# A change to a kernel

A Trainium2 kernel in Tile. Each change is traced through the code before it is run; then its result is given, and at the end why.

## The inputs

From the reference program:

~~~python
kernel_name = 'mk_gnn_preln_d1_gnn_r8_08bc4e'
_drawn_inputs = setup_inputs
def setup_inputs(seed: int=0):
    np.random.seed(seed)
    _w = jnp.asarray
    def _rec_inputs():
        import jax
        import jax.numpy as jnp
        _gk = jax.random.key(seed)
        x = -0.0003713 + 1 * jax.random.normal(jax.random.fold_in(_gk, 1), (12500, 128), jnp.float32)
        _s = jax.random.randint(jax.random.fold_in(_gk, 2), (200000,), 0, 12500, jnp.int32)
        _d = jax.random.randint(jax.random.fold_in(_gk, 3), (200000,), 0, 12500, jnp.int32)
        _loop = jnp.arange(12500, dtype=jnp.int32)
        src = jnp.concatenate([_s, _d, _loop])
        dst = jnp.concatenate([_d, _s, _loop])
        _o = jnp.argsort(dst, stable=True)
        src = src[_o]
        dst = dst[_o]
        edge_attr_48 = -4.21973e-05 + 0.999841 * jax.random.normal(jax.random.fold_in(_gk, 12), (412500, 48), jnp.float32)
        return (x, src, dst, edge_attr_48)
    x, src, dst, edge_attr_48 = _rec_inputs()
    def _L0_gnn_setup():
        import jax, jax.numpy as jnp
        import numpy as np
        N_NODES = 12500
        N_EDGES = 200000
        NODE_DIM = 128
        EDGE_DIM = 48
        GLOBAL_DIM = 64
        N_GRAPHS = 64
        HIDDEN = 256
        key = jax.random.key(seed)
        ks = jax.random.split(key, 9)
        nodes = jax.random.normal(ks[0], (N_NODES, NODE_DIM), dtype=jnp.float32)
        edges = jax.random.normal(ks[1], (N_EDGES, EDGE_DIM), dtype=jnp.float32)
        edge_index = jax.random.randint(ks[2], (2, N_EDGES), 0, N_NODES, dtype=jnp.int64)
        batch = jnp.sort(jax.random.randint(ks[3], (N_NODES,), 0, N_GRAPHS, dtype=jnp.int64))
        graph_globals = jax.random.normal(ks[4], (N_GRAPHS, GLOBAL_DIM), dtype=jnp.float32)
        in_dim = NODE_DIM + EDGE_DIM + GLOBAL_DIM
        s1 = 1.0 / np.sqrt(in_dim)
        s2 = 1.0 / np.sqrt(HIDDEN)
        W1 = jax.random.uniform(ks[5], (in_dim, HIDDEN), minval=-s1, maxval=s1, dtype=jnp.float32)
        b1 = jax.random.uniform(ks[6], (HIDDEN,), minval=-s1, maxval=s1, dtype=jnp.float32)
        W2 = jax.random.uniform(ks[7], (HIDDEN, NODE_DIM), minval=-s2, maxval=s2, dtype=jnp.float32)
        b2 = jax.random.uniform(ks[8], (NODE_DIM,), minval=-s2, maxval=s2, dtype=jnp.float32)
        return {'nodes': nodes, 'edges': edges, 'edge_index': edge_index, 'batch': batch, 'graph_globals': graph_globals, 'W1': W1, 'b1': b1, 'W2': W2, 'b2': b2}
    _L0_gnn_all = _L0_gnn_setup()
    _L0_gnn_in = {k: v for k, v in _L0_gnn_all.items() if k in ('graph_globals', 'W1', 'b1', 'W2', 'b2')}
    del _L0_gnn_all
    return {'x': x, 'src': src, 'dst': dst, 'edge_attr_48': edge_attr_48, 'L0_gnn_graph_globals': _L0_gnn_in['graph_globals'], 'L0_gnn_W1': _L0_gnn_in['W1'], 'L0_gnn_b1': _L0_gnn_in['b1'], 'L0_gnn_W2': _L0_gnn_in['W2'], 'L0_gnn_b2': _L0_gnn_in['b2']}
def setup_inputs(seed=0):
    import zlib
    import numpy as np
    out = dict(_drawn_inputs(seed))
    spreads = {}
    factors = {'L0_gnn_b1': 4.149}
    for name, (base, spread) in spreads.items():
        noise = np.random.default_rng([zlib.crc32(name.encode()), seed]).standard_normal(out[name].shape)
        drawn = base * np.exp(spread * noise) if base else spread * noise
        out[name] = jnp.asarray(drawn.astype(out[name].dtype))
    for name, factor in factors.items():
        out[name] = (out[name] * factor).astype(out[name].dtype)
    return out
~~~

## The kernel

This version passes the check below. Parts that the changes do not touch are left out, as marked.

~~~python
from contextlib import ExitStack
from itertools import groupby
import concourse.bass as bass
import concourse.tile as tile
from concourse import mybir
from concourse.bass import ds
from concourse._compat import with_exitstack
from concourse.masks import make_identity
F32 = mybir.dt.float32
I32 = mybir.dt.int32
AF = mybir.ActivationFunctionType
OP = mybir.AluOpType
# ... lines 13 to 15 left out
P = 128
EPS = 1e-5
T = 6
CE = P * T
CG = 4
GE = CG * CE
GI = 11
IE = GI * GE
IN = 1024
BN = 512
R = 4
ZP = 64
# ... lines 28 to 30 left out
WIN = 186
# ... lines 32 to 35 left out
SLOTS = [(1, 6), (2, 7), (3, 8), (4, 9), (5,), (10, 11)]
NS = len(SLOTS)
HI = 64
# ... lines 39 to 41 left out
    for bank, lo, hi in ((0, 0, BN), (1, BN, 2 * BN), (0, 2 * BN, 3 * BN)):
# ... lines 43 to 46 left out
class Flow:
    def __init__(self, nc, tc):
        self.nc, self.tc = nc, tc
        self.of = {"PE": nc.tensor, "ACT": nc.scalar, "DVE": nc.vector, "POOL": nc.gpsimd, "SP": nc.sync}
        self.seq = []
        self.at = None
    def op(self, eng, name, reads, writes, emit, dma=False, late=None, other=None):
        self.seq.append(dict(eng=eng, name=name, r=tuple(reads), w=tuple(writes), emit=emit, dma=dma, it=self.at, late=late or {}, other=other))
# ... lines 55 to 57 left out
    def order(self, loop):
        lo, hi = loop
        writer, readers, count = {}, {}, {}
        domain = lambda o: "D:" + o["name"] if o["dma"] else o["eng"]
        knows = {e: {} for e in self.of}
        self.body, self.ahead = {}, {e: {} for e in self.of}
        self.first = {}
        for n, o in enumerate(self.seq):
            o["n"] = n
            count[o["name"]] = count.get(o["name"], 0) + 1
            o["count"] = count[o["name"]]
            self.first.setdefault(o["name"], o)
        inside = lambda o: o["it"] is not None and lo <= o["it"] <= hi
        names = {o["name"] for o in self.seq if inside(o)}
# ... lines 72 to 77 stand in the diff
            deps = {}
            for k in o["r"] + o["w"]:
                if k in writer:
                    deps[writer[k]["n"]] = writer[k]
            for k in o["w"]:
                for d in readers.get(k, ()):
                    deps[d["n"]] = d
            o["waits"] = []
            if inside(o):
                for name, back in self.body.get(o["name"], []):
                    for d in self.at_name(name, o["it"] - back):
# ... lines 89 to 95 stand in the diff
                if not inside(o):
                    o["waits"].append(d)
                elif d["name"] in names:
                    self.body.setdefault(o["name"], []).append((d["name"], o["it"] - d["it"]))
                else:
                    self.ahead[e][d["name"]] = max(self.ahead[e].get(d["name"], 0), d["count"])
                learn(d)
            o["knew"] = dict(known)
# ... lines 104 to 110 left out
        waited |= {n for w in self.body.values() for n, _ in w} | {n for w in self.ahead.values() for n in w}
        made, self.sem, self.rank = {}, {}, {}
        for o in self.seq:
# ... lines 114 to 116 left out
            key = n if n in names or o["dma"] else o["eng"]
            if key not in made:
                made[key] = [self.tc.alloc_semaphore(key.replace(".", "_")), 0]
            self.sem[n] = made[key][0]
            made[key][1] += 1
            self.rank[n, o["count"]] = made[key][1]
        self.extra = {n: 0 for n in waited}
# ... lines 124 to 134 left out
    def unit(self, name):
        return 16 if self.first[name]["dma"] else 1
    def prepare(self, eng):
        for n, k in sorted(self.extra.items()):
            if k and self.first[n]["eng"] == eng:
                self.of[eng].sem_inc(self.sem[n], k * self.unit(n))
    def emit(self, o, waits, i, form=None):
        eng = self.of[o["eng"]]
        late = [(o["late"][n], s, v) for n, s, v in waits if n in o["late"]]
        waits = [(s, v) for n, s, v in waits if n not in o["late"]]
        alone = o["eng"] == "POOL" and not o["dma"]
        for s, v in waits[0 if alone else 1:]:
            eng.wait_ge(s, v)
# ... lines 148 to 152 left out
        if o["name"] in self.sem:
            made[-1].then_inc(self.sem[o["name"]], self.unit(o["name"]))
    def value(self, d):
        return (self.rank[d["name"], d["count"]] + self.extra[d["name"]]) * self.unit(d["name"])
    def straight(self, some):
        for o in some:
            self.emit(o, [(d["name"], self.sem[d["name"]], self.value(d)) for d in o["waits"]], o["it"])
    def run(self):
        lo, hi = self.loop
        nc = self.nc
        start = [o for o in self.seq if o["it"] is None or o["it"] < lo]
        body = [o for o in self.seq if o["it"] == lo]
        end = [o for o in self.seq if o["it"] is not None and o["it"] > hi]
        j = nc.tensor.alloc_register("turn")
        nc.tensor.reg_mov(j, 0)
        for e in self.of:
            self.prepare(e)
        self.straight([o for o in start if o["eng"] != "PE"])
        regs = {}
        for o in body:
            for n, back in self.body.get(o["name"], []):
                u = self.unit(n)
                key = (o["eng"], u, (self.at_lo[n] - lo - back + self.extra[n]) * u)
                if key not in regs:
# ... lines 177 to 185 stand in the diff
                u = self.unit(n)
                waits.append((n, self.sem[n], regs[(o["eng"], u, (self.at_lo[n] - lo - back + self.extra[n]) * u)]))
            self.emit(o, waits, i, form)
        def count(e):
            for (f, u, _), r in regs.items():
                if e == f:
                    self.of[e].reg_add(r, r, u)
        others = [e for e in self.of if e != "PE"]
        for e in others:
            ahead(e)
        until = {o["name"]: o["it"] for o in self.seq if o["it"] is not None and lo <= o["it"] <= hi}
        with nc.Fori(lo, hi + 1, 1, engines=[self.of[e].engine for e in others]) as i:
            for e in others:
                mine = [o for o in body if o["eng"] == e]
                for (until_, other), some in groupby(mine, lambda o: (until[o["name"]], tuple(sorted(o["other"] or {})))):
                    some = list(some)
                    with ExitStack() as last:
                        if other or until_ < hi:
                            last.enter_context(self.of[e].If(i < min(other, default=until_ + 1)))
                        for o in some:
                            repeat(o, i)
                    for k in other:
                        with self.of[e].If(i == k):
                            for o in some:
                                repeat(o, i, k)
                count(e)
        own = [o for o in body if o["eng"] == "PE"]
        pe = nc.tensor
        blocks = {}
        def part(name, over, come=True):
# ... lines 216 to 257 stand in the diff
    N, D = x.shape
    E, DE = edge_attr.shape
    G = graph_globals.shape[1]
    H = W1.shape[1]
    NCH = -(-E // CE)
    NFULL = E // CE
    TAIL = E - NFULL * CE
    TP = TAIL // T
    NB = -(-NCH // P)
    NH = H // P
    WA = 64
    with tc.tile_pool(name="any", bufs=1) as ap, tc.tile_pool(name="ps_any", bufs=1, space=PSUM) as pp:
        ident = ap.tile([P, P], F32, name="g_ident")
# ... lines 271 to 284 left out
        def block(c, rows):
            at = slice(c, c + rows) if isinstance(c, int) else ds(c, rows)
# ... lines 287 to 295 left out
            for t in range(T):
                pt = pp.tile([P, P], F32, name="g_pt")
# ... lines 298 to 303 left out
        full, rows = NFULL - b, NCH - b
# ... lines 305 to 313 left out
        def windows(ev, rv, c):
            lo, hi = [nc.values_load(row[0:1, c], min_val=0, max_val=N - 1,
# ... lines 316 to 319 left out
            with tc.For_i(lo, hi + 1, WA) as at:
                at = nc.s_assert_within(at, 0, N - 1, skip_runtime_bounds_check_because="at most hi")
# ... lines 322 to 338 left out
        w1h = ap.tile([D, H], F32, name="g_w1h")
        w1a = ap.tile([DE, H], F32, name="g_w1a")
        w1u = ap.tile([G, H], F32, name="g_w1u")
        w2 = ap.tile([P, NH, D], F32, name="g_w2")
        b1_sb = ap.tile([P, NH], F32, name="g_b1")
        u = ap.tile([G, 1], F32, name="g_u")
        b2_sb = ap.tile([P, D], F32, name="g_b2")
# ... lines 346 to 358 left out
        def rows_of(v, a, m):
            return (v[a:a + m] if isinstance(a, int) else v[ds(a, m)])
# ... lines 361 to 412 left out
):
    nc = tc.nc
    N, D = x.shape
    E, DE = edge_attr.shape
    G = graph_globals.shape[1]
    H = W1.shape[1]
    NH = H // P
    NIT = E // IE
    NCH = -(-E // CE)
    NFULL = E // CE
    TAIL = E - NFULL * CE
    TP = TAIL // T
    NG = -(-NCH // CG)
    NB = -(-NCH // P)
# ... lines 427 to 436 left out
    const = sbufs.enter_context(tc.tile_pool(name="const", bufs=1))
    psum = sbufs.enter_context(tc.tile_pool(name="psum", bufs=1, space=PSUM))
    def bank(name):
        return psum.tile([P, BN], F32, name=name)
    S = [bank("s0"), bank("s1")]
    agg = [bank("ax"), bank("ay")]
    pt = bank("pt")
    ph = [bank("ph0"), bank("ph1")]
    po = bank("po")
# ... lines 446 to 449 left out
    off = const.tile([P, (NIT + 1) * GI + 1], F32)
# ... lines 451 to 457 left out
    near, far_ = [[v for v in edge if v[3] == bk] for bk in (1, 0)]
    assert sum(v[2] for v in near) == sum(v[2] for v in far_) == WIN
    pln = const.tile([P, WIN], F32)
    plf = const.tile([P, WIN], F32)
    ssf = const.tile([P, 2, DE], F32)
    ss = [const.tile([P, len(p), DE], F32, name=f"ss{s}") for s, p in enumerate(SLOTS)]
    two = (("a", R), ("b", R))
    xt = [const.tile([P, r, D], F32, name=f"x{k}") for k, r in two]
    xn = [const.tile([P, r, D], F32, name=f"xn{k}") for k, r in two]
    hT = [const.tile([P, r, P], F32, name=f"ht{k}") for k, r in two]
    ag = [const.tile([P, r, n], F32, name=f"ag{k}") for k, r, n in (("s", R, P), ("r", R, RP))]
    hid = [const.tile([P, NH, R, n], F32, name=f"hid{k}") for k, n in (("a", P), ("b", P), ("r", ZP))]
# ... lines 470 to 473 left out
    RD = R * D
    hold = [const.tile([P, (NIT + 2) * RD], F32, name=f"hold{k}") for k in ("a", "b")]
    assert (NB + DF) * CE <= NIT * RD
    ssr = const.tile([P, 2, DE], F32)
    w1h = const.tile([D, H], F32)
    w1a = const.tile([P, H], F32)
    w1u = const.tile([G + 1, H], F32)
    w2 = const.tile([P, NH, D], F32)
    u = const.tile([G + 1, 1], F32)
    b2_sb = const.tile([P, D], F32)
    bias = const.tile([P, NH], F32)
    ident = const.tile([P, P], F32)
# ... lines 486 to 489 left out
    base = const.tile([P, NIT + 1, GI], F32)
    nmod_i = const.tile([P, 1], I32)
    nmod = const.tile([P, 1], F32)
    nofar = const.tile([P, 1], F32)
# ... lines 494 to 500 stand in the diff
    mf = [const.tile([P, P // CG], F32, name=f"mf{k}") for k in range(NB)]
    vv = const.tile([P, NB * P // CG], F32)
    wcol = const.tile([P, 1], F32)
    wmax = const.tile([1, 1], F32)
    f = Flow(nc, tc)
    op = f.op
    A, B, Z = 0, 1, 2
    def dma(eng, name, reads, writes, dst_ap, src_ap, other=None):
        def emit(i):
            with nc.allow_non_contiguous_dma(reason="small pieces"):
                return [f.of[eng].dma_start(dst_ap(i) if callable(dst_ap) else dst_ap, src_ap(i) if callable(src_ap) else src_ap)]
        op(eng, name, reads, writes, emit, dma=True, other=other)
    def load_dst(b, tail=False):
        rows = min(P, NCH - b * P)
        full = min(P, NFULL - b * P)
        d = di[b]
        k = f"di{b}"
        if not tail:
# ... lines 519 to 527 stand in the diff
        for k, g in enumerate(SLOTS[s]):
            if only not in (None, k):
                continue
            dma("SP", f"le{s}.{k}", [], [f"e{s}.{k}"], e[s][:, k * CG:(k + 1) * CG],
                lambda i, g=g: span(edge_attr, i, lambda i: (i + j) % NIT * IE + g * GE, GE).rearrange("(c p t) d -> p c (t d)", p=P, t=T))
    FULL = NFULL - (NIT * GI + 1) * CG
    def load_rest():
        at = (NIT * GI + 1) * GE
        dma("SP", "lez", [], ["e0.0", "e0.1"], e[0][:, :FULL], edge_attr[at:at + FULL * CE].rearrange("(c p t) d -> p c (t d)", p=P, t=T))
# ... lines 537 to 554 stand in the diff
        return rows, min(P // CG, NG - b * P // CG), b * P // CG
    def dst_1(b):
        rows, n, g0 = dst_shape(b)
        d = di[b]
        k = f"di{b}"
        src = [k] + ([k + "r", k + "s"] if b == NB - 1 else [])
        op("DVE", f"fc{b}", src, [f"fc{b}"], lambda i: [nc.vector.tensor_copy(fc[b][:rows], d[:rows, 0:1])])
        k = b % DF
        op("DVE", f"df{b}", src + [f"fc{b}"], [f"df{k}"], lambda i: [
            nc.vector.tensor_scalar(df[k][:rows], d[:rows], fc[b][:rows], (V - 1) / 2, OP.subtract, OP.subtract)])
        op("DVE", f"mf{b}", [f"fc{b}", "m4"], [f"mf{b}"], lambda i: [nc.vector.tensor_scalar(mf[b][:rows], m4[:rows], fc[b][:rows], None, OP.mult)])
    def dst_2(b):
        rows, n, g0 = dst_shape(b)
        ob, ok = agg[0], "of"
        op("PE", f"of{b}", [f"mf{b}", "aq"], [ok], lambda i: [
            nc.tensor.matmul(ob[:, g0:g0 + n], aq[:rows].rearrange("c k n -> c (k n)"), mf[b][:rows, :n], start=True, stop=True, skip_group_check=True)])
        dv = df[b % DF].rearrange("c (p t) -> c t p", t=T)
        rv = rel[:, :, b * P:b * P + rows]
        for t0 in range(0, T, 3):
            key, bk = (("PT", pt), ("PH0", ph[0]), ("PO", po))[(2 * b + t0 // 3) % 3]
            pv = bk[:, :3 * P].rearrange("p (t c) -> p t c", t=3)
            op("PE", f"td{b}.{t0}", [f"df{b % DF}", "ident"], [key],
               lambda i, t0=t0, pv=pv: [nc.tensor.transpose(pv[:, t, :rows], dv[:rows, t0 + t, :], ident[:rows, :rows]) for t in range(3)])
            op("ACT", f"cd{b}.{t0}", [key], [f"rel{b}.{t0}"], lambda i, t0=t0, pv=pv: [nc.scalar.copy(rv[:, t0:t0 + 3], pv[:, :, :rows])])
# ... lines 579 to 587 left out
        op("DVE", "fa", [f"rel{b}.{t0}" for b in range(NB) for t0 in (0, 3)], ["far"], lambda i: [nc.vector.tensor_reduce(
            far, rel[:, :, :NCH], AX.XY, OP.max, apply_absolute_value=True)])
    def verdict_0():
        v0 = NG - 1
        live = NV * (NCH - v0 * CG)
        vs = [f"vv{b}" for b in range(NB)]
        op("DVE", "w0", vs, ["worst1"], lambda i: [nc.vector.tensor_reduce(worst[:, 0:1], vv[:, :v0], AX.X, OP.max, apply_absolute_value=True)])
        op("DVE", "w1", vs, ["worst2"], lambda i: [nc.vector.tensor_reduce(worst[:live, 1:2], vv[:live, v0:NG], AX.X, OP.max, apply_absolute_value=True)])
        f.chain("DVE", "w2", ["worst1", "worst2"], ["worst"],
            lambda: nc.vector.tensor_reduce(worst[:, 2:3], worst[:, 0:2], AX.X, OP.max),
            lambda: nc.vector.tensor_scalar(worst[:, 2:3], worst[:, 2:3], -(WIN - V) / 2, None, OP.add))
    def verdict_1():
        farthest()
        f.chain("DVE", "wc", ["worst", "far"], ["wcol"],
            lambda: nc.vector.tensor_scalar(wcol, far, -(V - 1) / 2, None, OP.add),
            lambda: nc.vector.tensor_tensor(wcol, wcol, worst[:, 2:3], OP.max))
    def verdict_2():
        op("PE", "wt", ["wcol", "ident"], ["PO"], lambda i: [nc.tensor.transpose(po[:1, :P], wcol, ident)])
# ... lines 606 to 608 left out
    def cols(ap, i, a, n):
        return ap[:, ds(a(i), n)] if not isinstance(i, int) else ap[:, a(i):a(i) + n]
    def fetch(j):
        it = (f.at or 0) + j
        g0, g1 = it * GI + 1, min(NG, (it + 1) * GI + 1)
        m = GI * CG
        blocks = [b for b in range(NB) if b * P < g1 * CG and (b + 1) * P > g0 * CG]
        rv = rel_i.rearrange("p g (c t) -> p (g c) t", t=T)
        at = lambda i: ((i + j) * GI + 1) * CG
        op("DVE", "fr", ["relz"] + [f"rel{b}.{t0}" for b in blocks for t0 in (0, 3)], ["rel_i"], lambda i: [nc.vector.tensor_scalar(
            rv, (rel[:, :, at(i):at(i) + m] if isinstance(i, int) else rel[:, :, ds(at(i), m)]).rearrange("p t c -> p c t"),
            0.0, None, OP.add)])
    def fetch_off(j):
        it = (f.at or 0) + j
        g0, g1 = it * GI + 1, min(NG, (it + 1) * GI + 1)
        blocks = [b for b in range(NB) if b * P < g1 * CG and (b + 1) * P > g0 * CG]
        op("DVE", "fo", ["offz"] + [f"off{b}" for b in blocks], ["off_i"], lambda i: [nc.vector.tensor_scalar(
            off_i, cols(off, i, lambda i: (i + j) * GI + 1, GI), 0.0, None, OP.add)])
    def onehot(name, o, reads, r):
        k, n = r.shape[1], r.shape[2]
        ov = o.rearrange("p (k n) v -> p k n v", k=k)
        op("DVE", f"oh{name}", reads + ["iota_v"], [f"oh{name}"], lambda i: [nc.vector.tensor_tensor(
            ov, iota_v[:, None, None, :].to_broadcast([P, k, n, V]), r[:, :, :, None].to_broadcast([P, k, n, V]), OP.is_equal)])
# ... lines 632 to 634 left out
    def onehots(s):
        g = SLOTS[s]
        onehot(s, oh[s], ["rel_i"], rel_i[:, g[0] - 1:g[0]] if len(g) == 1 else rel_i[:, g[0] - 1:g[1]:g[1] - g[0]])
    def split(name, o, some, reads, value):
        emits, c = [], 0
        for j, frm, w, _, _ in some:
            emits.append((c, j, frm, w))
            c += w
        op("DVE", name, reads + ["iota_w"], [name], lambda i: [
            nc.vector.tensor_scalar(o[:, c:c + w], iota_w[:, frm:frm + w], value(j), None, OP.is_equal) for c, j, frm, w in emits])
    def places_near():
        split("pln", pln, near, ["off_i"], lambda j: off_i[:, SLOTS[-1][j] - 1:SLOTS[-1][j]])
    def places_far():
        split("plf", plf, far_, ["off_i"], lambda j: off_i[:, SLOTS[-1][j] - 1:SLOTS[-1][j]])
    def place_ends(sides):
        todo = []
        for side in sides:
            sv, pv, some = ((ss[5], pln, near), (ssf, plf, far_))[side]
# ... lines 653 to 656 left out
        todo.sort(key=lambda v: (v[0], 1 - v[1]))
# ... lines 658 to 664 left out
    def places(s):
        windows(s, pl[s], ["off_i"], [off_i[:, v - 1:v] for v in SLOTS[s]])
# ... lines 667 to 675 left out
    def sums(s):
        m = len(SLOTS[s])
        add_up(s, s % 2, oh[s], e[s], ss[s], [f"e{s}.{j}" for j in range(m)], m * CG)
    def place(s, fresh=(), part=None):
        groups, sv, pv = SLOTS[s], ss[s], pl[s]
        todo = [(n, j) + v for j, g in enumerate(groups) for n, v in enumerate(pieces(g)) if part is None or v[0] == part]
        todo.sort(key=lambda v: v[2] if len(groups) == 1 else (v[0] if v[1] == 0 else 1 - v[0], v[1]))
# ... lines 683 to 693 left out
    def stats(k):
        op("DVE", f"st{k}", [f"x{k}"], [f"st{k}"], lambda i: [nc.vector.bn_stats(st[:, k * R + r], xt[k][:, r]) for r in range(R)])
    def variance():
        s, v = sm, st
        op("DVE", "sm0", [f"st{k}" for k in (A, B)], ["sma"], lambda i: [
            nc.vector.tensor_tensor(s[:, 0:2], v[:, :, 1:3].rearrange("p r c -> p c r"), v[:, :, 4:6].rearrange("p r c -> p c r"), OP.add)])
        op("DVE", "sm1", [f"st{k}" for k in (A, B)], ["smb"], lambda i: [
            nc.vector.tensor_tensor(s[:, 2], v[:, :, 1], v[:, :, 4], OP.subtract)])
        f.chain("DVE", "sm2", ["sma"], ["smb"],
            lambda: nc.vector.tensor_tensor(s[:, 2], s[:, 2], s[:, 2], OP.mult),
            lambda: nc.vector.scalar_tensor_tensor(s[:, 3], s[:, 2], D / 4.0, s[:, 1], OP.mult, OP.add))
    def root():
        op("ACT", "sq", ["smb", "eps"], ["sc"], lambda i: [nc.scalar.activation(sc, sm[:, 3], AF.Sqrt, bias=eps, scale=1.0 / D)])
    def shift():
        f.chain("DVE", "sh", ["sma"], ["sc", "sh"],
            lambda: nc.vector.reciprocal(sc, sc),
            lambda: nc.vector.scalar_tensor_tensor(sh, sm[:, 0], -0.5, sc, OP.mult, OP.mult))
    def norm(k, some=range(R)):
        c = k * R
        for r in some:
# ... lines 714 to 729 stand in the diff
        op(eng, f"ag{k}", [f"bk{k % 2}"], [f"ag{k}"], lambda i: [
            copy(ag[k // 2][h:h + DE], agg[k % 2][h:h + DE, :n * R].rearrange("p (c r) -> p r c", r=R))])
    def layer_x(name, key, o, k, a, first=True):
        src = hT[A][:, :, Z0:ZP] if k == Z else hT[k]
        op("PE", f"hh{name}", [f"hT{k % 2}", "w1h"], [key], lambda i: [
            nc.tensor.matmul(o, w1h[:, a * P:(a + 1) * P], src, start=first, stop=False, skip_group_check=True)])
    def layer_e(name, key, o, k, a):
        h = HI * (k % 2)
        op("PE", f"ha{name}", [f"ag{k}", "w1a", "w1b"], [key], lambda i: [
            nc.tensor.matmul(o, w1a[h:h + DE, a * P:(a + 1) * P], ag[k // 2][h:h + DE], start=False, stop=True, skip_group_check=True)])
    def relu(name, key, o, k, a):
        h = hid[k][:, a, :, Z0:] if k == Z else hid[k][:, a]
        op("ACT", f"hi{name}", [key, "bias"] + ["hidz"] * (k == Z), [f"hid{k}.{a}"], lambda i: [
            nc.scalar.activation(h, o, AF.Relu, bias=bias[:, a:a + 1])])
    middle = [(a, k) + v for a, bs in ((1, (("PT", pt), ("PO", po))), (0, (("PH0", ph[0]), ("PH1", ph[1])))) for k, v in enumerate(bs)]
    def layers(fn, some=range(2 * NH)):
        for n in some:
            a, k, key, bk = middle[n]
# ... lines 748 to 756 stand in the diff
        n = P // ZP
        for h in range(R // n):
# ... lines 759 to 789 stand in the diff
            out=ident, in_=ident, compare_op=OP.not_equal, fill=1.0, base=0, pattern=[[-1, P]], channel_multiplier=1), ["ident"])
        pool("s5z", ["ssf"], lambda: nc.gpsimd.memset(ssf[:, 0], 0.0))
        pool("io0", ["nmod_i"], lambda: nc.gpsimd.iota(nmod_i, pattern=[[0, 1]], base=0, channel_multiplier=1))
        pool("io1", ["iota_v"], lambda: nc.gpsimd.iota(iota_v, pattern=[[2, V]], base=1 - V, channel_multiplier=0, allow_small_or_imprecise_dtypes=True))
        pool("io2", ["base"], lambda: nc.gpsimd.iota(base, pattern=[[IN, NIT + 1], [GSTEP, GI]], base=(WIN - V) // 2 - BACK, channel_multiplier=0,
                                                     allow_small_or_imprecise_dtypes=True))
        pool("io3", ["iota_w"], lambda: nc.gpsimd.iota(iota_w, pattern=[[1, WIN]], base=0, channel_multiplier=0, allow_small_or_imprecise_dtypes=True))
        pool("offz", ["offz"], lambda: nc.gpsimd.memset(off[:, NG:], 0.0))
        dma("POOL", "lw1u", [], ["w1u"], w1u[:G], W1[D + DE:D + DE + G])
# ... lines 799 to 809 stand in the diff
            lambda: nc.vector.tensor_copy(nmod, nmod_i),
            lambda: nc.vector.tensor_scalar(nofar, nmod, float(V), 4096.0, OP.is_ge, OP.mult),
            lambda: nc.vector.tensor_tensor(nmod, nmod, nofar, OP.add))
        op("DVE", "m4", ["ident"], ["m4"], lambda i: [nc.vector.tensor_reduce(m4, ident.rearrange("c (g k) -> c g k", k=CG), AX.X, OP.add)])
        f.chain("DVE", "aq", ["ident"], ["a4", "aq"],
# ... lines 815 to 959 stand in the diff
        for a in range(NH):
            layer_e(f"z{a}", "S0", zr[a], Z, a)
        for a in range(NH):
            relu(f"z{a}", "S0", zr[a], Z, a)
        verdict_2()
        second(B, ph[1], "PH1", -1)
        store("sob", B, NIT - 1, "ACT")
        second_z(pt, "PT")
        store_z("SP")
        for e_ in f.of:
            op(e_, f"rb{e_}", ["bad"], [], lambda i, e_=e_: [f.of[e_].reg_load(flag_of[f.of[e_].engine], bad[0:1, 0:1])])
# ... lines 971 to 973 left out
    for it in range(NIT):
        body(it)
    epilogue()
# ... lines 977 to 983 stand in the diff
        f.run()
    isbad = nc.snap(flags, min_val=0, max_val=1)
    sbufs.close()
    with tc.If(isbad >= 1, label="skip"):
        general(tc, x, dst, edge_attr, graph_globals, W1, b1, W2, b2, out)
_INS = ["x", "dst", "edge_attr_48", "L0_gnn_graph_globals", "L0_gnn_W1", "L0_gnn_b1", "L0_gnn_W2", "L0_gnn_b2"]
# ... lines 990 to 1010 left out
~~~

## The check

Each version is built for the chip and then run in the instruction-level simulator with its race detector on. The run must end, and the outputs must be finite and agree with the reference within bounds. A version can fail by a data race, a semaphore race, a deadlock, NaN or inf, wrong values, a read of memory that it has not written, or a refusal by the build. The simulator fills memory that was never written with NaN and refuses most reads of bytes that still belong to an earlier tile. Tile gives a tile its slot at its first write; tiles of one tag take their slots in the order in which the code first writes them, while other ready work may be reordered; a deadlock over slots is found when the kernel is built. The race detector takes semaphore waits and drains, with what follows from them, as order. Queue order serves between TensorE's matmuls and transposes, except in the row-tile case below; on another engine it does not order a compute instruction's write after an earlier compute instruction's read, whatever the distance. It also counts as data races, when nothing orders them, two engines on one PSUM bank and 32-partition quadrant, reads included; two matmuls from different row tiles of one tiling mode into one bank and quadrant; and two Pool instructions in which different Q7 cores both read or both write the same 16 partitions, the cores being counted from each operand's start partition. A wait on an engine's compute instruction covers its earlier compute instructions. Most reads of SBUF or PSUM bytes last written under another tensor's name are refused, padding included.

## Change 1, to the kernel above

~~~diff
--- before.py
+++ after.py
@@ -72,6 +72,9 @@
         for o in self.seq:
             e, known = o["eng"], knows[o["eng"]]
             def learn(d):
+                if d["name"] in self.brief:
+                    known["W:" + d["name"]] = max(known.get("W:" + d["name"], -1), d["n"])
+                    return
                 for k, v in d["knew"].items():
                     known[k] = max(known.get(k, -1), v)
                 known[domain(d)] = max(known.get(domain(d), -1), d["n"])
@@ -89,7 +92,7 @@
                         learn(d)
             for n in sorted(deps, reverse=True):
                 d = deps[n]
-                if known.get(domain(d), -1) >= d["n"]:
+                if max(known.get(domain(d), -1), known.get("W:" + d["name"], -1)) >= d["n"]:
                     continue
                 if domain(d) == e == domain(o) == "PE":
                     continue
@@ -177,9 +180,10 @@
                     r = self.of[o["eng"]].alloc_register(f"w_{o['eng']}_{len(regs)}")
                     self.of[o["eng"]].reg_mov(r, key[2] + lo * u)
                     regs[key] = r
-        def ahead(e):
+        def ahead(e, late=False):
             for n, c in sorted(self.ahead[e].items()):
-                self.of[e].wait_ge(self.sem[n], (self.rank[n, c] + self.extra[n]) * self.unit(n))
+                if (e == "PE" and n in self.weights) == late:
+                    self.of[e].wait_ge(self.sem[n], (self.rank[n, c] + self.extra[n]) * self.unit(n))
         def repeat(o, i, form=None):
             waits = []
             for n, back in self.body.get(o["name"], []):
@@ -216,42 +220,77 @@
             if come:
                 pe.br("pe_" + name)
             blocks[name] = nc.switch_bb("pe_" + name, parent=blocks[over]) if over else nc.switch_bb("pe_" + name)
-        stop = self.stop
+        def either(under, yes, no):
+            pe.br_lt(j, under, on_true="pe_" + yes, on_false="pe_" + no)
+        cut = [o["name"] for o in own].index(self.mark)
         todo = [o for o in start if o["eng"] == "PE"]
-        turn = [o["name"] for o in own].index(self.turn)
         half = [o["name"] for o in todo].index(self.half)
+        n = 4
+        turns = hi - lo + 1
         part("head", None)
         pe.reg_add(j, j, 1)
-        pe.br_cmp(j, 5, "pe_second", "pe_early", "IS_GE")
+        pe.br_cmp(j, n + 1, "pe_second", "pe_early", "IS_GE")
         part("second", "head", False)
-        for o in own[turn:]:
+        for o in own[cut:]:
             repeat(o, None)
         count("PE")
         pe.br("pe_gate")
         part("early", "head", False)
-        pe.br_cmp(j, 2, "pe_early1", "pe_touch", "IS_GE")
+        either(2, "early3", "early1")
         part("early1", "early", False)
-        pe.br_lt(j, 3, on_true="pe_work0", on_false="pe_early2")
+        either(3, "work0", "early2")
         part("work0", "early1", False)
         self.straight(todo[:half])
-        pe.br("pe_head")
+        pe.br("pe_early3")
         part("early2", "early1", False)
-        pe.br_lt(j, 4, on_true="pe_at_stop", on_false="pe_work1")
+        either(4, "work1", "early3")
         part("work1", "early2", False)
         self.straight(todo[half:])
         ahead("PE")
+        pe.br("pe_early3")
+        part("early3", "early", False)
+        either(2, "head", "early4")
+        part("early4", "early3", False)
         pe.br("pe_gate")
-        part("touch", "early", False)
+        part("gate", "head", False)
+        either(n, "at_stop", "gate1")
+        part("gate1", "gate", False)
+        either(n + turns, "first", "after")
+        part("first", "gate1", False)
+        at = "first"
+        for name, some in groupby(own[:cut], lambda o: o["name"]):
+            some = list(some)
+            if name == self.stop:
+                part("at_stop", "gate")
+                either(3, "head", "at_stop1")
+                part("at_stop1", "at_stop", False)
+                either(n, "if_" + self.brief[0], "go")
+                part("go", "at_stop1", False)
+                at = "go"
+            if name not in self.brief:
+                for o in some:
+                    repeat(o, None)
+                continue
+            first = name == self.brief[0]
+            part("if_" + name, "at_stop1" if first else at)
+            either(n + 1, "brief_" + name, "whole_" + name)
+            at = "if_" + name
+            part("brief_" + name, at, False)
+            if first:
+                either(n, "head", "brief")
+                part("brief", "brief_" + name, False)
+                ahead("PE", True)
+            for o in some:
+                if o["name"] in self.sem:
+                    pe.sem_inc(self.sem[o["name"]], 1)
+            pe.br("pe_both_" + name)
+            part("whole_" + name, at, False)
+            for o in some:
+                repeat(o, None)
+            part("both_" + name, at)
+            at = "both_" + name
         pe.br("pe_head")
-        part("gate", "head", False)
-        for o in own[:turn]:
-            if o["name"] == stop:
-                part("at_stop", "head")
-                pe.br_lt(j, 4, on_true="pe_head", on_false="pe_go")
-                part("go", "at_stop", False)
-            repeat(o, None)
-        pe.br_lt(j, hi - lo + 4, on_true="pe_head", on_false="pe_after")
-        part("after", "go", False)
+        part("after", "gate1", False)
         self.straight(end)
 def general(tc, x, dst, edge_attr, graph_globals, W1, b1, W2, b2, out):
     nc = tc.nc
@@ -494,7 +533,7 @@
     m4 = const.tile([P, P // CG], F32)
     a4 = const.tile([P, CG], F32)
     aq = const.tile([P, CG, NV], F32)
-    spare = hold[0][:, RD:]
+    spare = hold[0][:, 2 * RD:]
     di = [spare[:, b * CE:(b + 1) * CE].bitcast(I32) for b in range(NB)]
     df = [spare[:, (NB + k) * CE:(NB + k + 1) * CE] for k in range(DF)]
     fc = [const.tile([P, 1], F32, name=f"fc{k}") for k in range(NB)]
@@ -519,9 +558,9 @@
             dma("SP", f"ld{b}", [], [k], d[:full], dst[b * P * CE:(b * P + full) * CE].rearrange("(c e) -> c e", e=CE))
         elif full < rows:
             n = CE // TAIL
-            dma("ACT", f"ld{b}r", [], [k + "r"], d[full:rows, :n * TAIL].rearrange("a (n e) -> a n e", e=TAIL),
+            dma("SP", f"ld{b}r", [], [k + "r"], d[full:rows, :n * TAIL].rearrange("a (n e) -> a n e", e=TAIL),
                 dst[None, None, E - TAIL:E].to_broadcast([1, n, TAIL]))
-            dma("ACT", f"ld{b}s", [], [k + "s"], d[full:rows, n * TAIL:], dst[None, E - TAIL:E - TAIL + CE - n * TAIL])
+            dma("SP", f"ld{b}s", [], [k + "s"], d[full:rows, n * TAIL:], dst[None, E - TAIL:E - TAIL + CE - n * TAIL])
     def span(ap, i, a, n):
         return ap[ds(a(i), n)] if not isinstance(i, int) else ap[a(i):a(i) + n]
     def load_e(s, j, only=None):
@@ -537,18 +576,18 @@
         dma("SP", "lezt", [], ["e0.1", "ezt"], e[0][:TP, FULL], edge_attr[E - TAIL:E].rearrange("(p t) d -> p (t d)", t=T))
     def rows_of(ap, i, a, m, r):
         return span(ap, i, a, m * r).rearrange("(p r) d -> p (r d)", r=r)
-    def load_x(k, n):
+    def load_x(k, n, eng="ACT"):
         rest = lambda i: [nc.scalar.dma_start(xt[A][:ZP].rearrange("p r d -> p (r d)"), x[N - ZP * R:].rearrange("(p r) d -> p (r d)", r=R))]
         none = lambda i: [nc.scalar.nop(nofuse=True)]
-        dma("ACT", f"lx{k}", [], [f"x{k}"], xt[k].rearrange("p r d -> p (r d)"),
+        dma(eng, f"lx{k}", [], [f"x{k}"], xt[k].rearrange("p r d -> p (r d)"),
             lambda i: rows_of(x, i, lambda i: (i + n) % NIT * IN + k * BN, P, R), other={NIT - n: rest if k == A else none})
     def store(name, k, j, eng="SP"):
-        dma(eng, name, [f"hold{k}.{j}"], [], rows_of(out, j, lambda j: j * IN + k * BN, P, R), hold[k][:, j * RD:(j + 1) * RD])
+        dma(eng, name, [f"hold{k}.{j}"], [], rows_of(out, j, lambda j: j * IN + k * BN, P, R), hold[k][:, (j + 1) * RD:(j + 2) * RD])
     def store_z(eng):
         q = Z0 + RP - RP % 16
         for tag, lo, hi in (("", Z0, q), ("t", q, ZP)):
             dma(eng, "soz" + tag, [f"hold{A}.{NIT}"], [], out[N - (ZP - lo) * R:N - (ZP - hi) * R].rearrange("(p r) d -> p (r d)", r=R),
-                hold[A][lo:hi, NIT * RD:(NIT + 1) * RD])
+                hold[A][lo:hi, (NIT + 1) * RD:])
     flat = base.rearrange("p i g -> p (i g)")
     def dst_shape(b):
         rows = min(P, NCH - b * P)
@@ -714,16 +753,14 @@
             op("ACT", f"xn{k}.{r}", [f"x{k}", "sc", "sh"], [f"xn{k}"], lambda i, r=r: [
                 nc.scalar.activation(xn[k][:, r], xt[k][:, r], AF.Relu, bias=sh[:, c + r:c + r + 1], scale=sc[:, c + r:c + r + 1])])
     def held(k, i, j):
-        return cols(hold[k], i, lambda i: (i + j) * RD, RD).rearrange("p (r d) -> p r d", r=R)
+        return cols(hold[k], i, lambda i: (i + 1 + j) * RD, RD).rearrange("p (r d) -> p r d", r=R)
     def add_b(k, n):
         op("POOL", f"xb{k}", [f"x{k}", "b2"] + (["spare"] if k == A and f.at + n > 0 else []), [f"hold{k}.{f.at + n}"], lambda i: [
             nc.gpsimd.tensor_tensor(held(k, i, n), xt[k], b2_sb[:, None, :].to_broadcast([P, R, D]), OP.add)])
-    def turn(k):
-        pv = S[k].rearrange("p (r c) -> p r c", r=R)
-        op("PE", f"tu{k}", [f"xn{k}", "ident"], [f"S{k}"], lambda i: [nc.tensor.transpose(pv[:, r], xn[k][:, r], ident) for r in range(R)])
-    def turned(k):
-        pv = S[k].rearrange("p (r c) -> p r c", r=R)
-        op("ACT", f"hT{k}", [f"S{k}"], [f"hT{k}"], lambda i: [nc.scalar.copy(hT[k], pv)])
+    def turn(k, bk, key):
+        pv = bk.rearrange("p (r c) -> p r c", r=R)
+        op("PE", f"tu{k}", [f"xn{k}", "ident"], [key], lambda i: [nc.tensor.transpose(pv[:, r], xn[k][:, r], ident) for r in range(R)])
+        op("ACT", f"hT{k}", [key], [f"hT{k}"], lambda i: [nc.scalar.copy(hT[k], pv)])
     def sums_out(k, eng="ACT"):
         h, n = HI * (k % 2), RP if k == Z else P
         copy = nc.scalar.copy if eng == "ACT" else nc.vector.tensor_copy
@@ -748,9 +785,8 @@
             fn(f"{k}.{a}", key, bk.rearrange("p (r c) -> p r c", r=R), k, a)
     def second(k, bk, key, j):
         ov = bk.rearrange("p (r d) -> p r d", r=R)
-        for a in reversed(range(NH)):
-            op("PE", f"w2{k}.{a}", [f"hid{k}.{a}", "w2"], [key], lambda i, a=a: [
-                nc.tensor.matmul(ov[:, r], hid[k][:, a, r], w2[:, a], start=(a == NH - 1 and r == 0), stop=True, skip_group_check=True) for r in range(R)])
+        op("PE", f"w2{k}", [f"hid{k}.{a}" for a in range(NH)] + ["w2"], [key], lambda i: [
+            nc.tensor.matmul(ov[:, r], hid[k][:, a, r], w2[:, a], start=(a == 0), stop=(a == NH - 1)) for r in range(R) for a in range(NH)])
         op("DVE", f"ho{k}", [key] + (["spare"] if k == A else []), [f"hold{k}.{f.at + j}"], lambda i: [
             nc.vector.tensor_tensor(held(k, i, j), ov, held(k, i, j), OP.add)])
     def second_z(bk, key):
@@ -759,31 +795,30 @@
             op("PE", f"w2{Z}.{h}", [f"hid{Z}.{a}" for a in range(NH)] + ["w2"], [key], lambda i, h=h: [
                 nc.tensor.matmul(bk[:, h * D:(h + 1) * D], hid[Z][:, a, h * n:(h + 1) * n], w2[:, a], start=(a == 0), stop=(a == NH - 1))
                 for a in range(NH)])
-        rows = hold[A][:ZP, NIT * RD:(NIT + 1) * RD].rearrange("p (h s d) -> p s h d", s=n, d=D)
+        rows = hold[A][:ZP, (NIT + 1) * RD:].rearrange("p (h s d) -> p s h d", s=n, d=D)
         op("DVE", f"ho{Z}", [key], [f"hold{A}.{NIT}"], lambda i: [
             nc.vector.tensor_tensor(rows[:, s], bk[s * ZP:(s + 1) * ZP, :R // n * D].rearrange("p (h d) -> p h d", d=D), rows[:, s], OP.add)
             for s in range(n)])
     def prologue():
         f.at = -1
+        for b in range(NB):
+            load_dst(b)
+            load_dst(b, True)
+        dma("SP", "le5.1", [], ["e5.1"], e[5][:, CG:], edge_attr[:GE].rearrange("(c p t) d -> p c (t d)", p=P, t=T))
+        load_e(0, 1, 0)
         for k in (A, B):
-            load_x(k, 1)
-        for b in range(NB - 1):
-            load_dst(b)
-        load_dst(NB - 1, True)
-        dma("ACT", "lw1h", [], ["w1h"], w1h, W1[0:D])
-        dma("ACT", "lw1a", [], ["w1a"], w1a[0:DE], W1[D:D + DE])
-        dma("ACT", "lw1b", [], ["w1b"], w1a[HI:HI + DE], W1[D:D + DE])
-        dma("ACT", "lw2", [], ["w2"], w2, W2.rearrange("(a p) d -> p a d", p=P))
-        dma("ACT", "lb2", [], ["b2"], b2_sb, b2[None, :].to_broadcast([P, D]))
-        dma("SP", "le5.1", [], ["e5.1"], e[5][:, CG:], edge_attr[:GE].rearrange("(c p t) d -> p c (t d)", p=P, t=T))
-        for s in range(NS):
+            load_x(k, 1, "SP")
+        load_e(0, 1, 1)
+        dma("SP", "lw1h", [], ["w1h"], w1h, W1[0:D])
+        dma("SP", "lb2", [], ["b2"], b2_sb, b2[None, :].to_broadcast([P, D]))
+        for s in range(1, NS):
             for k in (0, 1):
-                if (s, k) == (5, 1):
-                    continue
-                if k < len(SLOTS[s]):
+                if (s, k) != (5, 1) and k < len(SLOTS[s]):
                     load_e(s, 1, k)
-            if s == 0:
-                load_dst(NB - 1)
+            if s == 1:
+                dma("SP", "lw1a", [], ["w1a"], w1a[0:DE], W1[D:D + DE])
+                dma("SP", "lw1b", [], ["w1b"], w1a[HI:HI + DE], W1[D:D + DE])
+                dma("SP", "lw2", [], ["w2"], w2, W2.rearrange("(a p) d -> p a d", p=P))
         pool = lambda name, w, fn, r=(): op("POOL", name, r, w, lambda i: [fn()])
         pool("id0", ["ident"], lambda: nc.gpsimd.memset(ident, 0.0))
         pool("id1", ["ident"], lambda: nc.gpsimd.affine_select(
@@ -799,11 +834,14 @@
         dma("POOL", "lu", [], ["u"], u[:G], graph_globals[0:1].rearrange("a g -> g a"))
         dma("POOL", "lb1", [], ["b1"], w1u[G:], b1[None, :])
         pool("relz", ["relz"], lambda: nc.gpsimd.memset(rel[:, :, NCH:], 0.0))
+        pool("holdz", ["hold0.-1"], lambda: nc.gpsimd.memset(hold[0][:, :RD], 0.0))
+        pool("holdy", ["hold1.-1"], lambda: nc.gpsimd.memset(hold[1][:, :RD], 0.0))
         pool("hidz", ["hidz"], lambda: nc.gpsimd.memset(hid[Z][:, :, :, :Z0], 0.0))
         op("DVE", "c0", [], ["eps", "zero", "worst1", "worst2"], lambda i: [
             nc.vector.memset(zero, 0.0), nc.vector.memset(eps, EPS), nc.vector.memset(worst, 0.0)])
         op("DVE", "u1", [], ["u1"], lambda i: [nc.vector.memset(u[G:], 1.0)])
-        op("DVE", "sz", [], ["bk1"], lambda i: [nc.vector.memset(agg[1][:, :DE], 0.0)])
+        op("DVE", "sz", [], ["bk1", "S0", "S1", "PH0"], lambda i: [
+            nc.vector.memset(v, 0.0) for v in (agg[1][:, :DE], S[0][:, :2 * DE], S[1], ph[0][:, 3 * P:])])
         op("ACT", "c1", ["eps"], ["sc"], lambda i: [nc.scalar.activation(sc[:, 0:1], eps, AF.Sqrt, bias=eps)])
         f.chain("DVE", "nm", [], ["nmod_i", "nmod"],
             lambda: nc.vector.tensor_scalar(nmod_i, nmod_i, NV - 1, None, OP.bitwise_and),
@@ -815,145 +853,120 @@
             lambda: nc.vector.tensor_reduce(a4, ident.rearrange("c (g k) -> c k g", k=CG), AX.X, OP.add),
             lambda: nc.vector.tensor_copy(aq, a4[:, :, None].to_broadcast([P, CG, NV])))
         op("DVE", "c3", ["iota_v"], ["iota_v"], lambda i: [nc.vector.tensor_scalar(iota_v, iota_v, 0.5, None, OP.mult)])
-        dst_1(0)
-        dst_2(0)
-        stats(A)
-        stats(B)
-        variance()
-        root()
-        dst_1(1)
-        shift()
-        norm(A)
-        add_b(A, 1)
-        add_b(B, 1)
-        dst_2(1)
-        fetch(1)
+        for b in range(NB):
+            dst_1(b)
+            dst_2(b)
         onehot(5, oh[5][:, q:], ["rel0.0", "rel0.3"], rel[:, :, :CG].rearrange("p t c -> p c t"))
         op("PE", "su5", ["oh5", "e5.1"], ["bk1"], lambda i: [
             nc.tensor.matmul(agg[1][NV * c:NV * c + V, :DE], oh[5][:, (CG + c) * T + t], e[5][:, CG + c, t * DE:(t + 1) * DE],
                              start=(t == 0), stop=(t == T - 1), skip_group_check=True)
             for t in range(T) for c in range(CG)])
         load_e(5, 1, 1)
-        norm(B)
+        op("ACT", "ssf", ["bk1"], ["ssf", "bk1"], lambda i: [nc.scalar.copy(ssf[:, 1], agg[1][:, :DE])])
+        fetch(1)
         onehots(0)
-        turn(A)
-        turned(A)
-        dst_1(2)
-        dst_2(2)
-        turn(B)
-        turned(B)
-        load_x_next(2)
-        dst_1(3)
-        dst_2(3)
-        dst_1(4)
-        dst_2(4)
-        onehots(1)
         op("PE", "bi", ["w1u", "u", "u1", "b1"], ["of"], lambda i: [
             nc.tensor.matmul(agg[0][:, NG + a:NG + a + 1], w1u[:, a * P:(a + 1) * P], u, start=True, stop=True, skip_group_check=True) for a in range(NH)])
-        layers(layer_x, (0, 1))
-        op("ACT", "ssf", ["bk1"], ["ssf", "bk1"], lambda i: [nc.scalar.copy(ssf[:, 1], agg[1][:, :DE])])
-        onehots(2)
-        onehots(3)
-        onehots(4)
-        onehots(5)
         stats(A)
         stats(B)
         variance()
+        root()
+        onehots(1)
+        shift()
+        norm(A)
+        norm(B)
+        add_b(A, 1)
+        add_b(B, 1)
+        onehots(2)
         dst_3("of", range(NB))
         op("DVE", "bj", ["of"], ["bias"], lambda i: [nc.vector.tensor_scalar(bias, agg[0][:, NG:NG + NH], 0.0, None, OP.add)])
         op("DVE", "spare", [], ["spare", "bk0"] + [f"di{b}" for b in range(NB)] + [f"di{NB - 1}r", f"di{NB - 1}s"] + [f"df{k}" for k in range(DF)],
            lambda i: [nc.vector.memset(spare[:, 0:1], 0.0)])
-        split("plf", plf, far_, ["off0"], lambda j: off[:, 0:1])
+        for s in (3, 4, 5):
+            onehots(s)
         fetch_off(1)
         for s in range(NS - 1):
             places(s)
         places_near()
+        split("plf", plf, far_, ["off0"], lambda j: off[:, 0:1])
     def load_x_next(n):
         for k in (A, B):
             load_x(k, n)
     def body(it):
         f.at = it
-        def add_slots(s):
-            sums(s)
-            if it < NIT - 1:
-                load_e(s, 1)
-        more = it < NIT - 1
+        def add_slots(*some):
+            for s in some:
+                sums(s)
+                if it < NIT - 1:
+                    load_e(s, 1)
         fetch(1)
         add_slots(0)
+        load_x_next(1)
         onehots(0)
-        add_slots(1)
-        add_slots(2)
+        add_slots(1, 2)
+        onehots(1)
+        turn(A, pt, "PT")
+        second(A, ph[0], "PH0", -1)
+        turn(B, po, "PO")
+        onehots(2)
+        layers(layer_x)
+        stats(A)
+        stats(B)
+        variance()
         root()
-        shift()
-        onehots(1)
-        add_slots(3)
-        norm(A, (0,))
-        add_slots(4)
-        norm(A, (1,))
-        add_slots(5)
-        norm(A, (2, 3))
-        norm(B, (0,))
         add_b(A, 1)
         add_b(B, 1)
-        if more:
-            for s in (2, 3, 4, 5):
-                onehots(s)
+        shift()
+        norm(A, (0,))
+        add_slots(3)
+        norm(A, (1,))
+        onehots(3)
+        add_slots(4)
+        norm(A, (2,))
+        onehots(4)
+        add_slots(5)
+        norm(A, (3,))
+        norm(B, (0, 1))
+        onehots(5)
         place(0, (0, 1))
         for s in (1, 2, 3, 4):
             place(s)
         place_ends((0, 1))
         sums_out(A)
         sums_out(B)
-        norm(B, (1, 2, 3))
-        if more:
-            load_x_next(2)
-        layers(layer_x, (2, 3))
+        second(B, S[1], "S1", -1)
         layers(layer_e)
-        layers(relu, (0, 2, 1, 3))
-        if more:
-            turn(A)
-            turn(B)
-            turned(A)
-            turned(B)
         keep_ends()
         places_far()
         fetch_off(1)
-        places(0)
-        places(1)
-        if more:
-            for s in (2, 3, 4):
-                places(s)
-            places_near()
-            second(A, ph[0], "PH0", 0)
-            second(B, ph[1], "PH1", 0)
-            layers(layer_x, (0, 1))
-            stats(A)
-            stats(B)
-            variance()
+        layers(relu)
+        norm(B, (2, 3))
+        for s in (0, 1, 2, 3, 4):
+            places(s)
+        places_near()
     def epilogue():
         f.at = NIT
         load_rest()
         for j in range(NIT - 1):
             for k in (A, B):
                 store("soh", k, j)
-        verdict_0()
-        verdict_1()
-        turn(A)
-        turned(A)
+        turn(A, S[0], "S0")
         rest = lambda j, c: P if j * CG + c < FULL else TP
         op("PE", "sur", ["oh0", "oh1", "e0.0", "e0.1", "ezt"], ["S1"], lambda i: [
             nc.tensor.matmul(S[1][NV * c:NV * c + V, j * DE:(j + 1) * DE], oh[j][:rest(j, c), c * T + t], e[0][:rest(j, c), j * CG + c, t * DE:(t + 1) * DE],
                              start=(t == 0), stop=(t == T - 1), skip_group_check=True)
             for j, t, c in [(j, t, c) for j in range(2) for t in range(T) for c in range(CG) if j * CG + c < RC]])
-        op("DVE", "ssr", ["S1"], ["ssr"], lambda i: [nc.vector.tensor_copy(ssr.rearrange("p j d -> p (j d)"), S[1][:, :2 * DE])])
+        op("ACT", "ssr", ["S1"], ["ssr"], lambda i: [nc.scalar.copy(ssr.rearrange("p j d -> p (j d)"), S[1][:, :2 * DE])])
         place_ends((1,))
+        verdict_0()
+        verdict_1()
         second(A, ph[0], "PH0", -1)
         store("soa", A, NIT - 1)
         todo = [(j,) + v for j, g in enumerate((1, 2)) for v in pieces(g)]
         op("PE", "pcr", ["ssr", "pl0", "pl1"], ["bk0"], lambda i: [
             nc.tensor.matmul(agg[bk][:DE, at:at + w], ssr[:, j], pl[j][:, 0, frm:frm + w], start=False, stop=True, skip_group_check=True)
             for j, bk, at, frm, w in todo])
-        sums_out(Z, "DVE")
+        sums_out(Z)
         zr = [S[0][:, a * RN:(a + 1) * RN].rearrange("p (r c) -> p r c", r=R) for a in range(NH)]
         for a in range(NH):
             layer_x(f"z{a}", "S0", zr[a], Z, a, a == 0)
@@ -977,7 +990,8 @@
     f.at = NIT + 1
     ends = [f"x{k}" for k in (A, B)] + [f"hold{k}.{j}" for k in (A, B) for j in range(NIT + 1)]
     op("SP", "end", [], ends, lambda i: [nc.sync.nop(nofuse=True)])
-    f.stop, f.turn, f.half = "su3", "tu0", "of1"
+    f.mark, f.half, f.stop = "ha0.1", "of2", "su2"
+    f.brief, f.weights = ("w20", "w21"), ("lw1h", "lw1a", "lw1b", "lw2")
     f.order((0, NIT - 1))
     tc.mark_branch_hint_location("skip", engines=[ET.PE, ET.DVE])
     with tc.tile_critical(no_gpsimd_drain=True):
~~~

### Trace

1. The hunks in order.
- `learn` and the skip test: ops in `self.brief` teach only a `W:` key.
- `ahead(e, late)`: PE's waits on `weights` are split off.
- PE control flow is rebuilt around register `j`, with `brief` and `whole` forms of `w20`, `w21`.
- `spare` moves to `hold[0][:, 2 * RD:]`.
- Tail `dst` loads move to SP. `load_x` takes an engine.
- `store`, `store_z`, `held`, `second_z` shift one slot up in `hold`.
- `turn` takes a bank and absorbs `turned`. `second` runs `r` outer, `a` inner.
- Prologue: loads reordered, `holdz`/`holdy` memsets, `sz` zeroes parts of S0, S1, PH0, and the second round of stats and the turns are removed.
- Body: turns go to PT and PO, `second(A, ph[0], ..., -1)`, `second(B, S[1], ..., -1)`, `onehots` unconditional.
- Epilogue: `ssr` and `sums_out(Z)` go to ACT. New `mark`, `half`, `stop`, `brief`, `weights`.

2. Sizes. CE=768, GE=3072, IE=33792, E=412500, so NIT=12, NCH=538, NB=5, NG=135, RD=512. `hold` has 14 slots. The body's `held(k,i,-1)` is slot i, and `add_b(k,1)` is slot i+2, at most 13. Slot 13 is `(NIT + 1) * RD:`, which `store_z` reads. `store(k,j)` reads slot j+1, which `ho` of trip j+1 finishes, or the epilogue for j=11. The new `spare` spans 12·512 elements, exactly the bound of `assert (NB + DF) * CE <= NIT * RD`. The prologue `add_b(A, 1)` writes slot 1, below `spare`. Trip 0 writes slot 2, and `f.at + n > 0` gives it the `spare` read. The indices agree.

3. PE walk, with n=4, turns=12.
- j=1: early, early3, head.
- j=2: work0, early3, early4, gate, at_stop, head.
- j=3: work1 and `ahead("PE")`, gate, at_stop, at_stop1, `if_w20`, `brief_w20`, head.
- j=4: gate1, first. This runs `su0`, `su1`, falls into at_stop, go, `su2`, the turns and the brief forms. `ahead("PE", True)` runs in `brief`, the block that `brief_w20` branches to, before the first `hh` matmul reads `w1h`.
- j=5: second runs `own[cut:]` of trip 0, `count("PE")`, then first for trip 1 in whole form.
- j=15 runs first for trip 11. j=16 finishes trip 11, then 16<16 fails and `pe_after` follows.

That is twelve trips, each counted once.

4. What do the brief forms drop? On trip 0 they skip both the matmuls and their waits in `repeat`, and issue `pe.sem_inc(self.sem[o["name"]], 1)` instead. The Trainium skill, page PSUM — Partial Sum Buffer, states that a sequencer instruction waits only for earlier instructions to be dispatched, so such an increment is no completion signal. The `W:` rule stops the waiter from inheriting PE's progress from it. From that wait it also credits the waiter with no order against earlier PE work on that bank.

5. `ho0` on trip 0. It reads all of `ph[0]` and waits for `w20`, `spare` and `holdz`. Is every byte written? `td` ops write `bk[:, :3 * P]`. Keys are `(2b + t0//3) % 3`, so PH0 serves td0.3, td2.0 and td3.3. Blocks 0, 2 and 3 have 128 rows, so columns 0 to 383 are written. `sz` covers `3 * P:`. Ordering: DVE `fetch(1)` in the prologue covers chunks 4 to 47, block 0 only. Trip 0's fetch covers chunks 48 to 91, also block 0. However, `spare` writes every `df{k}`, whose readers are the `td` ops, so DVE waits for the last PE transposes. ACT's `cd3.3` read of PH0 is followed by later ACT ops such as `sq`, which the prologue's `shift` waits for, and that wait covers earlier ACT work. Slot 0 receives finite junk and is never stored. PH0 is closed.

6. The next writer of PH0 on trip 0 is `hh0.0`, with key PH0. It depends on reader `ho0` and on `w20` (PE to PE, skipped), so it carries its own wait on DVE. That closes it.

7. `ho1` on trip 0 reads all of `S[1]`, under key S1. The earlier users of S1 are `sums(1)`, `sums(3)` and `sums(5)`, through `add_up(s, s % 2, ...)`. The body of `add_up` is left out. The printed names `su2`, `su3`, the `ss[s]` argument and the `sz` zeroing of `S[0][:, :2 * DE]` indicate a PE write into `S[s % 2]` followed by a copy out to `ss[s]`. In `order`, the dependencies of `ho1` are the last writer of S1, which is `w21`, and the writer of `hold1.-1`. Readers of S1 are not dependencies of a read. In whole form `w21` waits for the copy into `ss[5]` and follows `su5` in queue order. In brief form `order` credits DVE with neither link.

8. Does DVE learn it another way before `ho1`? The DVE ops ahead of it are `onehots(3)`, `onehots(4)` and `onehots(5)`, which write `oh{s}` and so wait for reader `su{s}` of the same trip. `oh5` therefore orders `ho1` after every PE write to S1. The copy into `ss[5]` comes after `su5`. Nothing printed between `onehots(5)` and `second(B, S[1], "S1", -1)` is certainly on DVE:
- `place` and `place_ends` issue matmuls.
- `sums_out(A)` and `sums_out(B)` default to ACT.

PE waits for the `ss[5]` copy in `place_ends((0, 1))`, which reads `ss[5]`, and the `sem_inc` for `w21` follows it in PE's stream. If that wait is attached to the matmul, whether it also holds back the sequencer increment is not shown here. `emit` issues `waits[1:]` as `wait_ge`. The handling of `waits[0]` is in left-out lines.

9. Consequence. If the `ss[5]` copy runs on ACT, then ACT reading S1 columns 0 to 95 and DVE reading all of S1 share bank and quadrants. That PSUM page lists read against read as a collision. DVE is free right after `oh5`. The ordering rests only on whether PE's increment inherits a wait. The copy's engine is not printed. The printed `norm(A, ...)` calls interleaved with `add_slots` and the ACT `ssf` and `ssr` copies place similar work on ACT.

10. Semaphores. Each brief increment adds 1, matching `unit`, so `w20` and `w21` reach 12 in the loop. The next increment comes from trip 1's matmul, which waits on users of its bank that follow `ho` of trip 0. For `w20`, `hh0.0` waited on `ho0`. The counts stay unambiguous.

11. Remaining places.
- `second` completes `a`=0,1 for each `r` before the next `start`, which clears bits and not data, so the sums hold.
- `load_x_next(1)` on trip i loads block i+1 after the `norm` and `add_b` readers of the earlier `x`. Trip 11 loads the rest into A and issues a nop for B.
- `hid` read by `w2` on trip i+1 precedes that trip's `relu`.
- Trip 11's `onehots(1)` feeds `sur`, and `relz` covers chunks past 538.
- `memset(agg[1]...)` and the new PSUM memsets are fp32 on DVE, which is legal.

12. Weighing. Indices, trip counts, initial writes and weight waits close. The riskiest new access is `ho1` on trip 0 against the `ss[5]` copy from S1. The closing chain is that copy, then PE's wait in `place_ends`, then the `w21` increment later in PE's stream, and it has not been shown either sound or broken. No fault is certain on the printed lines, and a bank conflict on S1 is the first candidate. The forecast is a narrow pass.

Verdict before the run: it passes the check (chance of passing: 57 in 100).

### Result

The version passed the check. It also gave the right result on a Trainium2 chip.

## Why change 1 passed

A near version read memory that it had not written, or went out of bounds:

~~~text
RuntimeError: Attempt to read data for psum tensor ph0_70 (id: 6) accessed memory that's partially uninitialized
~~~

From that version to this one:

~~~diff
--- before.py
+++ after.py
@@ -73,4 +73,7 @@
             e, known = o["eng"], knows[o["eng"]]
             def learn(d):
+                if d["name"] in self.brief:
+                    known["W:" + d["name"]] = max(known.get("W:" + d["name"], -1), d["n"])
+                    return
                 for k, v in d["knew"].items():
                     known[k] = max(known.get(k, -1), v)
@@ -90,5 +93,5 @@
             for n in sorted(deps, reverse=True):
                 d = deps[n]
-                if known.get(domain(d), -1) >= d["n"]:
+                if max(known.get(domain(d), -1), known.get("W:" + d["name"], -1)) >= d["n"]:
                     continue
                 if domain(d) == e == domain(o) == "PE":
@@ -838,5 +841,6 @@
             nc.vector.memset(zero, 0.0), nc.vector.memset(eps, EPS), nc.vector.memset(worst, 0.0)])
         op("DVE", "u1", [], ["u1"], lambda i: [nc.vector.memset(u[G:], 1.0)])
-        op("DVE", "sz", [], ["bk1", "S0", "S1"], lambda i: [nc.vector.memset(v, 0.0) for v in (agg[1][:, :DE], S[0][:, :2 * DE], S[1][:, :2 * DE])])
+        op("DVE", "sz", [], ["bk1", "S0", "S1", "PH0"], lambda i: [
+            nc.vector.memset(v, 0.0) for v in (agg[1][:, :DE], S[0][:, :2 * DE], S[1], ph[0][:, 3 * P:])])
         op("ACT", "c1", ["eps"], ["sc"], lambda i: [nc.scalar.activation(sc[:, 0:1], eps, AF.Sqrt, bias=eps)])
         f.chain("DVE", "nm", [], ["nmod_i", "nmod"],
~~~

The weak place is trip 0 of `second(A, ph[0], "PH0", -1)`. There PE takes the brief form and issues `pe.sem_inc(self.sem[o["name"]], 1)` in place of the `w20` matmuls, so these do not run. DVE still runs `ho0`, which reads `ov`, all 512 columns of `ph[0]`. Until then only the `td` transposes have written that bank, through `bk[:, :3 * P]`, columns 0 to 383. The `sz` memset of `ph[0][:, 3 * P:]` writes the remaining 128.

The near version lacks that memset, and its run stopped on a read of `ph0_70`, "partially uninitialized". The message names no instruction; the reader is likely `ho0`. The refusal of a partly unwritten read comes from the message, and the coverage from the code. In the kernel before the change, the `w2` matmuls always filled four slices of 128 columns before `ho0` read them.

The same hunk widens the zeroing from `S[1][:, :2 * DE]` to all of `S[1]`, which `ho1` reads whole on trip 0. Omitting only that is not run.

The trip-0 sum lands in `hold[0][:, :RD]`, which `store` never reads, since it starts at `(j + 1) * RD`. The unwritten read would therefore likely not reach `out` on a chip (not run).

The trace in hindsight. Step 5 decided it: PH0 serves td0.3, td2.0 and td3.3, columns 0 to 383, and `sz` covers the rest. Step 1 is false in "zeroes parts of S0, S1, PH0": `S[1]` is zeroed whole. Step 7 did not check who writes all of `S[1]` before `ho1` reads it; that memset does. Steps 7 to 9 rested on the left-out `add_up` and `emit` lines and guessed ACT for the `ss[5]` copy. Step 12 ranked that S1 conflict first; the race detector reported none in the passing version, which settles the doubt for the check only. The one correct chip run does not prove that order.

To carry over. When a change skips a matmul group on one trip but keeps the engine read of its PSUM bank, list column by column who wrote that bank, under that tile's name, before the read on that trip.
